# A change to a kernel

A Trainium2 kernel in raw Bass. Each change is traced through the code before it is run; then its result is given, and at the end why.

## The inputs

The reference program's inputs, by name, type and shape:

~~~text
r_price: float32 [2048]
r_x_cat: int32 [26, 2048]
L0_rec_emb_tables: float32 [26, 12500, 64]
L0_rec_Wp: float32 [1, 64]
L0_rec_bp: float32 [64]
L0_rec_W1: float32 [64, 128]
L0_rec_b1: float32 [128]
L0_rec_W2: float32 [128, 64]
L0_rec_b2: float32 [64]
L0_rec_Wt1: float32 [415, 256]
L0_rec_bt1: float32 [256]
L0_rec_Wt2: float32 [256, 1]
L0_rec_bt2: float32 [1]
~~~

## The kernel

This version passes the check below.

~~~python
from contextlib import ExitStack
import concourse.bass as bass
from concourse import mybir
FIELDS, VOCAB, BATCH, D = 26, 12500, 2048, 64
BM1, BM2, TM1 = 128, 64, 256
P = 128
TILES = BATCH // P
SLOTS = FIELDS + 1
PAD = 32
QUAD = 32
GROUP = P // QUAD
HALF = P // 2
UNITS = 2
UNIT = HALF // UNITS
GROUPS = HALF // GROUP
ROUNDS = 4
RG = GROUPS // ROUNDS
SLABS = -(-SLOTS // GROUP)
BANK = 512
CHUNKS = [(0, 8), (8, 16), (16, 24), (24, 26)]
WARM = {TILES - 2: (0, 12, 4, 1, 1), TILES - 1: (0, 7, 3, 1, 1)}
TO_GRAM, TO_TOP = 4, 5
NPAIR = SLOTS * (SLOTS - 1) // 2
ROW = FIELDS * D
WP, BP, B1, B2, BT1, WT2, BT2 = 0, 1, 2, 3, 4, 6, 8
CONSTS = 9
def rec_kernel(nc, price, x_cat, table, consts, w1, w2, wt1_pairs, wt1_dense, out):
    fp32, i32, u32 = mybir.dt.float32, mybir.dt.int32, mybir.dt.uint32
    ALU, ACT = mybir.AluOpType, mybir.ActivationFunctionType
    with ExitStack() as ctx:
        def sb(name, shape, dt=fp32):
            return ctx.enter_context(nc.sbuf_tensor(name, shape, dt))
        def pb(name, shape):
            return ctx.enter_context(nc.psum_tensor(name, shape, fp32))
        def sem(name):
            return ctx.enter_context(nc.semaphore(name))
        raw_idx = sb("raw_idx", [P, TILES * FIELDS], i32)
        field_base = sb("field_base", [P, FIELDS], i32)
        last_base = sb("last_base", [P, FIELDS], i32)
        wrap = sb("wrap", [P, TILES * FIELDS])
        wrapped = sb("wrapped", [P, TILES * FIELDS])
        clamped = sb("clamped", [P, TILES * FIELDS])
        row_idx = sb("row_idx", [P, TILES * FIELDS], u32)
        gathered = sb("gathered", [P, TILES * ROW])
        feats = sb("feats", [P, HALF, PAD])
        gram = sb("gram", [P, SLABS * P])
        ident = sb("ident", [P, P])
        price_bc = sb("price_bc", [P, BATCH])
        dense = sb("dense", [D, P])
        hidden = sb("hidden", [BM1, P])
        dense_out = sb("dense_out", [BM2, P])
        top = sb("top", [P, 2 * P])
        scores = sb("scores", [1, BATCH])
        consts_sb = sb("consts_sb", [P, CONSTS])
        w1_sb, w2_sb = sb("w1_sb", [D, BM1]), sb("w2_sb", [BM1, BM2])
        wt1p_sb, wt1d_sb = sb("wt1p_sb", [P, SLABS * TM1]), sb("wt1d_sb", [BM2, TM1])
        def const(col, part=slice(0, P)):
            return consts_sb[part, col:col + 1]
        ps_gram = [pb(f"ps_gram{i}", [P, 2 * BANK]) for i in range(2)]
        ps_trans = [pb(f"ps_trans{i}", [P, BANK]) for i in range(2)]
        ps_mlp = [pb(f"ps_mlp{i}", [P, BANK]) for i in range(2)]
        ps_top = [ps_mlp[m][:, 0:P] for m in range(2)]
        ps_hidden = ps_mlp[0][:, P:2 * P]
        ps_dense_out = ps_mlp[0][0:BM2, 2 * P:3 * P]
        ps_score = ps_mlp[1][0:1, P:2 * P]
        first_idx_loaded = sem("first_idx_loaded")
        idx_loaded = sem("idx_loaded")
        base_made = sem("base_made")
        idx_step = sem("idx_step")
        rows_made = sem("rows_made")
        small_loaded = sem("small_loaded")
        price_loaded = sem("price_loaded")
        pairs_loaded = sem("pairs_loaded")
        ident_zeroed = sem("ident_zeroed")
        ident_made = sem("ident_made")
        feats_zeroed = sem("feats_zeroed")
        chunk_gathered = [sem(f"chunk_gathered{c}") for c in range(len(CHUNKS))]
        chunk_transposed = [sem(f"chunk_transposed{c}") for c in range(len(CHUNKS))]
        trans_evac_dve = sem("trans_evac_dve")
        trans_evac_act = sem("trans_evac_act")
        dense_made = sem("dense_made")
        dense_slot_set = sem("dense_slot_set")
        hidden_summed = sem("hidden_summed")
        hidden_made = sem("hidden_made")
        dense_out_summed = sem("dense_out_summed")
        dense_out_made = sem("dense_out_made")
        gram_done = sem("gram_done")
        gram_evac_dve = sem("gram_evac_dve")
        gram_evac_act = sem("gram_evac_act")
        top_summed = [sem(f"top_summed{m}") for m in range(2)]
        top_made = sem("top_made")
        score_summed = sem("score_summed")
        score_stored = sem("score_stored")
        out_written = sem("out_written")
        rows = table.rearrange("f v d -> (f v) d")
        NC = len(CHUNKS)
        gram_to = gram[:, :].rearrange("p (j h g s) -> p h g j s", j=SLABS, h=2, g=GROUPS, s=GROUP)
        gram_from = [ps[:, :].rearrange("p (h g s j c) -> p h g s j c", h=2, g=RG, s=GROUP, j=PAD // GROUP, c=GROUP)
                     for ps in ps_gram]
        def evacuate_gram(copy, r, quads):
            last = None
            for s in quads:
                for c in range(GROUP):
                    last = copy(gram_to[QUAD * c:QUAD * (c + 1), :, RG * r:RG * (r + 1), :, s],
                                gram_from[r % 2][QUAD * s:QUAD * (s + 1), :, :, s, 0:SLABS, c])
            return last
        def evacuate_chunk(copy, c, q):
            f0, f1 = CHUNKS[c]
            n = (f1 - f0) // 2
            src = ps_trans[c % 2][:, 0:n * P].rearrange("p (k h b) -> p h b k", k=n, h=2)
            for h in range(2):
                last = copy(feats[D * h:D * (h + 1), :, 1 + f0 + q:f1 + q:2], src[D * q:D * (q + 1), h, :, :])
            return last
        def evacuate_unit_chunk(copy, c, kk):
            f0, f1 = CHUNKS[c]
            src = ps_trans[c % 2][:, :].rearrange("p (m q h b) -> p m q h b", m=BANK // P, q=2, h=2)
            for u in range(UNITS):
                slots = [s for s in range(f0 + kk, f1, 2) if s // (FIELDS // 2) == u]
                if not slots:
                    continue
                m0, n, f = (slots[0] - f0) // 2, len(slots), 1 + 2 * (slots[0] % (FIELDS // 2))
                for h in range(2):
                    dst = feats[D * h:D * (h + 1), UNIT * u:UNIT * (u + 1), f:f + 4 * n]
                    dst = dst.rearrange("p b (m r) -> p m r b", r=4)[:, :, 0:2, :]
                    last = copy(dst, src[D * kk:D * (kk + 1), m0:m0 + n, :, h, :])
            return last
        block = ctx.enter_context(nc.Block())
        @block.sync
        def _(sp):
            sp.dma_start(raw_idx[:, 0:FIELDS], x_cat[:, 0:FIELDS]).then_inc(first_idx_loaded, 16)
            sp.dma_start(raw_idx[:, FIELDS:], x_cat[:, FIELDS:]).then_inc(idx_loaded, 16)
            sp.dma_start(price_bc[:, :], price.rearrange("(o b) -> o b", o=1).to_broadcast([P, BATCH])).then_inc(price_loaded, 16)
            sp.dma_start(wt1p_sb[:, :], wt1_pairs).then_inc(pairs_loaded, 16)
            sp.wait_ge(score_stored, TILES + 1)
            sp.dma_start(out.rearrange("(o b) -> o b", o=1), scores[:, :]).then_inc(out_written, 16)
            sp.wait_ge(out_written, 16)
        @block.gpsimd
        def _(pool):
            pool.iota(field_base[:, :], pattern=[[VOCAB, FIELDS]], base=0, channel_multiplier=0).then_inc(base_made, 1)
            for q in range(2):
                pool.wait_ge(base_made, q + 1)
                pool.iota(last_base[HALF * q:HALF * (q + 1), :], pattern=[[0, UNITS], [2 * VOCAB, FIELDS // 2]],
                          base=q * VOCAB, channel_multiplier=0).then_inc(base_made, 1)
            pool.wait_ge(base_made, 3)
            pool.memset(ident[:, :], 0.0).then_inc(ident_zeroed, 1)
            pool.wait_ge(ident_zeroed, 1)
            pool.affine_select(out=ident[:, :], in_=ident[:, :], compare_op=ALU.not_equal, fill=1.0,
                               base=0, pattern=[[-1, P]], channel_multiplier=1).then_inc(ident_made, 1)
            for t in range(TILES):
                if t == 0:
                    pool.wait_ge(rows_made, 1)
                else:
                    pool.wait_ge(rows_made, 3)
                for c, (f0, f1) in enumerate(CHUNKS):
                    if t > 0:
                        pool.wait_ge(chunk_gathered[c], 16 * (f1 - f0) * t)
                    for f in range(f0, f1):
                        at = t * FIELDS + f
                        pool.indirect_dma_start(out=gathered[:, at * D:(at + 1) * D], out_offset=None, in_=rows,
                                                in_offset=bass.IndirectOffsetOnAxis(ap=row_idx[:, at:at + 1], axis=0))\
                            .then_inc(chunk_gathered[c], 16)
        @block.scalar
        def _(act):
            act.dma_start(consts_sb[:, :], consts).then_inc(small_loaded, 16)
            act.dma_start(w1_sb[:, :], w1).then_inc(small_loaded, 16)
            act.dma_start(w2_sb[:, :], w2).then_inc(small_loaded, 16)
            act.dma_start(wt1d_sb[:, :], wt1_dense).then_inc(small_loaded, 16)
            act.wait_ge(small_loaded, 16 * 4)
            act.wait_ge(price_loaded, 16)
            act.wait_ge(feats_zeroed, 1)
            act.sem_inc(trans_evac_act, 2)
            act.sem_inc(gram_evac_act, 2)
            act.sem_inc(score_stored, 1)
            def dense_features(dst, part, first, n, t):
                return nc.scalar.activation(dst, price_bc[part, t * P + first:t * P + first + n], ACT.Identity,
                                            bias=const(BP, part), scale=const(WP, part))
            def odd_fields(c, t, evacuate=evacuate_chunk):
                act.wait_ge(chunk_transposed[c], t + 1)
                evacuate(nc.scalar.copy, c, 1).then_inc(trans_evac_act, 1)
            def gram_round(r, t):
                act.wait_ge(gram_done, ROUNDS * t + r + 1)
                evacuate_gram(nc.scalar.copy, r, (2, 3)).then_inc(gram_evac_act, 1)
            def dense_parts(t):
                dense_features(dense[:, :], slice(0, D), 0, P, t).then_inc(dense_made, 1)
                dense_features(feats[0:D, :, 0], slice(0, D), 0, HALF, t).then_inc(dense_slot_set, 1)
                dense_features(feats[D:P, :, 0], slice(D, P), HALF, HALF, t).then_inc(dense_slot_set, 1)
            def hidden_relu(t):
                act.wait_ge(hidden_summed, t + 1)
                nc.scalar.activation(hidden[:, :], ps_hidden, ACT.Relu, bias=const(B1)).then_inc(hidden_made, 1)
            def dense_out_relu(t):
                act.wait_ge(dense_out_summed, t + 1)
                nc.scalar.activation(dense_out[:, :], ps_dense_out, ACT.Relu, bias=const(B2, slice(0, BM2)))\
                    .then_inc(dense_out_made, 1)
            def top_relu(t):
                act.wait_ge(top_summed[0], t + 1)
                nc.scalar.activation(top[:, 0:P], ps_top[0], ACT.Relu, bias=const(BT1)).then_inc(top_made, 1)
            def store_scores(t):
                act.wait_ge(score_summed, t + 1)
                nc.scalar.activation(scores[:, t * P:(t + 1) * P], ps_score, ACT.Identity,
                                     bias=const(BT2, slice(0, 1))).then_inc(score_stored, 1)
            def tile(t, first=False, next_evacuate=evacuate_chunk):
                dense_parts(t)
                odd_fields(1, t)
                hidden_relu(t)
                odd_fields(2, t)
                dense_out_relu(t)
                odd_fields(3, t)
                if not first:
                    store_scores(t - 1)
                for r in range(ROUNDS):
                    gram_round(r, t)
                odd_fields(0, t + 1, evacuate=next_evacuate)
                top_relu(t)
            odd_fields(0, 0)
            tile(0, first=True)
            for t in range(1, TILES - 2):
                tile(t)
            tile(TILES - 2, next_evacuate=evacuate_unit_chunk)
            t = TILES - 1
            dense_parts(t)
            odd_fields(1, t, evacuate_unit_chunk)
            hidden_relu(t)
            dense_out_relu(t)
            store_scores(t - 1)
            for r in range(ROUNDS // 2):
                gram_round(r, t)
            odd_fields(2, t, evacuate_unit_chunk)
            odd_fields(3, t, evacuate_unit_chunk)
            for r in range(ROUNDS // 2, ROUNDS):
                gram_round(r, t)
            top_relu(t)
            store_scores(t)
        @block.vector
        def _(dve):
            steps = [0]
            def step(instruction):
                instruction.then_inc(idx_step, 1)
                steps[0] += 1
                dve.wait_ge(idx_step, steps[0])
            def clamp(a, b):
                step(nc.vector.tensor_scalar(wrap[:, a:b], raw_idx[:, a:b], 0.0, float(VOCAB), ALU.is_lt, ALU.mult))
                step(nc.vector.tensor_tensor(wrapped[:, a:b], wrap[:, a:b], raw_idx[:, a:b], ALU.add))
                step(nc.vector.tensor_scalar(clamped[:, a:b], wrapped[:, a:b], 0.0, float(VOCAB - 1), ALU.max, ALU.min))
            dve.wait_ge(first_idx_loaded, 16)
            clamp(0, FIELDS)
            dve.wait_ge(base_made, 3)
            nc.vector.tensor_tensor(row_idx[:, 0:FIELDS], clamped[:, 0:FIELDS], field_base[:, :], ALU.add)\
                .then_inc(rows_made, 1)
            dve.wait_ge(idx_loaded, 16)
            clamp(FIELDS, TILES * FIELDS)
            a, b, e = FIELDS, (TILES - 1) * FIELDS, TILES * FIELDS
            nc.vector.tensor_tensor(row_idx[:, a:b].rearrange("p (t f) -> p t f", f=FIELDS),
                                    clamped[:, a:b].rearrange("p (t f) -> p t f", f=FIELDS),
                                    field_base[:, :].rearrange("p (o f) -> p o f", o=1)
                                    .to_broadcast([P, TILES - 2, FIELDS]), ALU.add).then_inc(rows_made, 1)
            nc.vector.tensor_tensor(row_idx[:, b:e], clamped[:, b:e], last_base[:, :], ALU.add)\
                .then_inc(rows_made, 1)
            nc.vector.memset(feats[:, :, :], 0.0).then_inc(feats_zeroed, 1)
            dve.wait_ge(feats_zeroed, 1)
            dve.wait_ge(small_loaded, 16 * 4)
            dve.sem_inc(trans_evac_dve, 2)
            dve.sem_inc(gram_evac_dve, 2)
            def even_fields(c, t, evacuate=evacuate_chunk):
                dve.wait_ge(chunk_transposed[c], t + 1)
                evacuate(nc.vector.tensor_copy, c, 0).then_inc(trans_evac_dve, 1)
            def gram_round(r, t):
                dve.wait_ge(gram_done, ROUNDS * t + r + 1)
                evacuate_gram(nc.vector.tensor_copy, r, (0, 1)).then_inc(gram_evac_dve, 1)
            def top_relu(t):
                dve.wait_ge(top_summed[1], t + 1)
                nc.vector.tensor_scalar(top[:, P:2 * P], ps_top[1], const(BT1 + 1), 0.0, ALU.add, ALU.max)\
                    .then_inc(top_made, 1)
            def tile(t, next_evacuate=evacuate_chunk):
                for c in range(1, NC):
                    even_fields(c, t)
                for r in range(ROUNDS):
                    gram_round(r, t)
                even_fields(0, t + 1, next_evacuate)
                top_relu(t)
            even_fields(0, 0)
            for t in range(TILES - 2):
                tile(t)
            tile(TILES - 2, evacuate_unit_chunk)
            t = TILES - 1
            even_fields(1, t, evacuate_unit_chunk)
            for r in range(ROUNDS // 2):
                gram_round(r, t)
            even_fields(2, t, evacuate_unit_chunk)
            even_fields(3, t, evacuate_unit_chunk)
            for r in range(ROUNDS // 2, ROUNDS):
                gram_round(r, t)
            top_relu(t)
        @block.tensor
        def _(pe):
            pe.wait_ge(ident_made, 1)
            pe.wait_ge(small_loaded, 16 * 4)
            pe.wait_ge(pairs_loaded, 16)
            def keep_warm(t, place, bank):
                if t in WARM and place > 0:
                    for _ in range(WARM[t][place - 1]):
                        nc.tensor.matmul(ps_trans[bank][:, 0:TM1], ident[:, :], wt1p_sb[:, 0:TM1], start=True, stop=True)
            def transpose_chunk(t, c):
                f0, f1 = CHUNKS[c]
                pe.wait_ge(trans_evac_dve, NC * t + c + 1)
                pe.wait_ge(trans_evac_act, NC * t + c + 1)
                keep_warm(t, c, c % 2)
                pe.wait_ge(chunk_gathered[c], 16 * (f1 - f0) * (t + 1))
                for k in range((f1 - f0) // 2):
                    f = f0 + 2 * k
                    last = nc.tensor.transpose(ps_trans[c % 2][:, k * P:(k + 1) * P],
                                               gathered[:, t * ROW + f * D:t * ROW + (f + 2) * D], ident[:, :])
                last.then_inc(chunk_transposed[c], 1)
            def hidden_layer(t):
                pe.wait_ge(dense_made, t + 1)
                nc.tensor.matmul(ps_hidden, w1_sb[:, :], dense[:, :], start=True, stop=True).then_inc(hidden_summed, 1)
            def dense_out_layer(t):
                pe.wait_ge(hidden_made, t + 1)
                nc.tensor.matmul(ps_dense_out, w2_sb[:, :], hidden[:, :], start=True, stop=True)\
                    .then_inc(dense_out_summed, 1)
            def gram_rounds(t, rounds, chunks):
                if chunks == NC and t in WARM:
                    pe.wait_ge(trans_evac_dve, NC * t + NC + 1)
                    pe.wait_ge(trans_evac_act, NC * t + NC + 1)
                    keep_warm(t, TO_GRAM, 0)
                pe.wait_ge(trans_evac_dve, NC * t + chunks + 2)
                pe.wait_ge(trans_evac_act, NC * t + chunks + 2)
                pe.wait_ge(dense_slot_set, 2 * t + 2)
                for r in rounds:
                    pe.wait_ge(gram_evac_dve, ROUNDS * t + r + 1)
                    pe.wait_ge(gram_evac_act, ROUNDS * t + r + 1)
                    for g in range(RG):
                        for h in range(2):
                            at = (RG * r + g) * GROUP
                            group = feats[D * h:D * (h + 1), at:at + GROUP, :].rearrange("p s j -> p (s j)")
                            last = nc.tensor.matmul(ps_gram[r % 2][:, h * BANK + g * P:h * BANK + (g + 1) * P],
                                                    group, group, start=True, stop=True)
                    last.then_inc(gram_done, 1)
            def top_layer(t):
                for m in range(2):
                    if m == 0:
                        pe.wait_ge(dense_out_made, t + 1)
                    else:
                        pe.wait_ge(score_stored, t + 1)
                    nc.tensor.matmul(ps_top[m], wt1d_sb[:, m * P:(m + 1) * P], dense_out[:, :], start=True, stop=False)
                    if m == 0:
                        keep_warm(t, TO_TOP, 1)
                        pe.wait_ge(gram_evac_dve, ROUNDS * t + ROUNDS + 2)
                        pe.wait_ge(gram_evac_act, ROUNDS * t + ROUNDS + 2)
                    for j in range(SLABS):
                        last = nc.tensor.matmul(ps_top[m], wt1p_sb[:, j * TM1 + m * P:j * TM1 + (m + 1) * P],
                                                gram[:, j * P:(j + 1) * P], start=False, stop=(j == SLABS - 1))
                    last.then_inc(top_summed[m], 1)
            def score(t):
                pe.wait_ge(top_made, 2 * t + 2)
                for m in range(2):
                    last = nc.tensor.matmul(ps_score, const(WT2 + m), top[:, m * P:(m + 1) * P],
                                            start=(m == 0), stop=(m == 1))
                last.then_inc(score_summed, 1)
            def tile(t, first=False):
                transpose_chunk(t, 1)
                if not first:
                    score(t - 1)
                hidden_layer(t)
                transpose_chunk(t, 2)
                dense_out_layer(t)
                transpose_chunk(t, 3)
                gram_rounds(t, range(ROUNDS), NC)
                transpose_chunk(t + 1, 0)
                top_layer(t)
            transpose_chunk(0, 0)
            tile(0, first=True)
            for t in range(1, TILES - 2):
                tile(t)
            tile(TILES - 2)
            t = TILES - 1
            transpose_chunk(t, 1)
            score(t - 1)
            hidden_layer(t)
            dense_out_layer(t)
            gram_rounds(t, range(ROUNDS // 2), 2)
            transpose_chunk(t, 2)
            transpose_chunk(t, 3)
            gram_rounds(t, range(ROUNDS // 2, ROUNDS), NC)
            top_layer(t)
            score(t)
def pair_places():
    slot = [f + 1 for f in range(FIELDS)] + [0]
    places = []
    for a in range(SLOTS):
        for b in range(a + 1, SLOTS):
            i, j = sorted((slot[a], slot[b]))
            places.append((QUAD * (j % GROUP) + i, j // GROUP))
    return places
def kernel(**inputs):
    import numpy as _np
    import concourse.bacc as _bacc
    from concourse import mybir as _mybir
    from concourse.bass_utils import run_bass_kernel_spmd as _run
    x = {k: _np.asarray(v) for k, v in inputs.items()}
    wt1 = x["L0_rec_Wt1"]
    at = _np.array(pair_places())
    pairs = _np.zeros((P, SLABS, TM1), wt1.dtype)
    pairs[at[:, 0], at[:, 1]] = wt1[:NPAIR]
    consts = _np.zeros((P, CONSTS), wt1.dtype)
    for half in (0, D):
        consts[half:half + D, WP] = x["L0_rec_Wp"][0]
        consts[half:half + D, BP] = x["L0_rec_bp"]
    consts[:BM1, B1] = x["L0_rec_b1"]
    consts[:BM2, B2] = x["L0_rec_b2"]
    consts[:, BT1:BT1 + 2] = x["L0_rec_bt1"].reshape(2, P).T
    consts[:, WT2:WT2 + 2] = x["L0_rec_Wt2"].reshape(2, P).T
    consts[0, BT2] = x["L0_rec_bt2"][0]
    cat = x["r_x_cat"].reshape(FIELDS, TILES, P)
    idx = cat.transpose(2, 1, 0).copy()
    idx[:, -1] = cat[:, -1].reshape(FIELDS // 2, 2, 2, UNITS, UNIT).transpose(1, 2, 4, 3, 0).reshape(P, FIELDS)
    idx = idx.reshape(P, TILES * FIELDS)
    laid = {
        "price": x["r_price"],
        "x_cat": idx,
        "table": x["L0_rec_emb_tables"],
        "consts": consts,
        "w1": x["L0_rec_W1"], "w2": x["L0_rec_W2"],
        "wt1_pairs": pairs.reshape(P, SLABS * TM1), "wt1_dense": wt1[NPAIR:],
    }
    nc = _bacc.Bacc("TRN2", target_bir_lowering=False, num_devices=1)
    arrays, args = {}, []
    for name, a in laid.items():
        a = _np.ascontiguousarray(a)
        arrays[f"in_{name}"] = a
        args.append(nc.dram_tensor(f"in_{name}", a.shape, _mybir.dt.from_np(a.dtype), kind="ExternalInput").ap())
    out = nc.dram_tensor("out_0", (BATCH,), _mybir.dt.float32, kind="ExternalOutput").ap()
    rec_kernel(nc, *args, out)
    r = _run(nc, [arrays], core_ids=[0])
    return r.results[0]["out_0"]
~~~

## The check

Each version is built for the chip and then run in the instruction-level simulator with its race detector on. The run must end, and the outputs must be finite and agree with the reference within bounds. A version can fail by a data race, a semaphore race, a deadlock, NaN or inf, wrong values, a read of memory that it has not written, or a refusal by the build. The simulator fills memory that was never written with NaN and refuses most reads of bytes that still belong to an earlier tile.

## Change 1, to the kernel above

~~~diff
--- before.py
+++ after.py
@@ -10,16 +10,20 @@
 QUAD = 32
 GROUP = P // QUAD
 HALF = P // 2
-UNITS = 2
-UNIT = HALF // UNITS
+UNITS = 4
+UNIT = P // UNITS
+SIDE = UNIT // 2
+COLS = FIELDS // UNITS
 GROUPS = HALF // GROUP
 ROUNDS = 4
 RG = GROUPS // ROUNDS
 SLABS = -(-SLOTS // GROUP)
 BANK = 512
 CHUNKS = [(0, 8), (8, 16), (16, 24), (24, 26)]
-WARM = {TILES - 2: (0, 12, 4, 1, 1), TILES - 1: (0, 7, 3, 1, 1)}
+WARM = {TILES - 2: (0, 12, 4, 1, 1), TILES - 1: (2, 6, 6, 1, 1)}
 TO_GRAM, TO_TOP = 4, 5
+UNIT_COLS = [[24 // UNITS * n + g for g in range(COLS)] + [24 + n // 2] * (n % 2 == 0) for n in range(UNITS)]
+EARLY = (UNITS - 1) * SIDE
 NPAIR = SLOTS * (SLOTS - 1) // 2
 ROW = FIELDS * D
 WP, BP, B1, B2, BT1, WT2, BT2 = 0, 1, 2, 3, 4, 6, 8
@@ -36,7 +40,6 @@
             return ctx.enter_context(nc.semaphore(name))
         raw_idx = sb("raw_idx", [P, TILES * FIELDS], i32)
         field_base = sb("field_base", [P, FIELDS], i32)
-        last_base = sb("last_base", [P, FIELDS], i32)
         wrap = sb("wrap", [P, TILES * FIELDS])
         wrapped = sb("wrapped", [P, TILES * FIELDS])
         clamped = sb("clamped", [P, TILES * FIELDS])
@@ -60,6 +63,10 @@
         ps_trans = [pb(f"ps_trans{i}", [P, BANK]) for i in range(2)]
         ps_mlp = [pb(f"ps_mlp{i}", [P, BANK]) for i in range(2)]
         ps_top = [ps_mlp[m][:, 0:P] for m in range(2)]
+        ps_top_parts = [ps_top[m].rearrange("p (h b) -> p h b", h=2) for m in range(2)]
+        top_parts = top[:, :].rearrange("p (m h b) -> p m h b", m=2, h=2)
+        gram_parts = gram[:, :].rearrange("p (j h b) -> p j h b", j=SLABS, h=2)
+        dense_out_parts = dense_out[:, :].rearrange("p (h b) -> p h b", h=2)
         ps_hidden = ps_mlp[0][:, P:2 * P]
         ps_dense_out = ps_mlp[0][0:BM2, 2 * P:3 * P]
         ps_score = ps_mlp[1][0:1, P:2 * P]
@@ -111,18 +118,19 @@
             for h in range(2):
                 last = copy(feats[D * h:D * (h + 1), :, 1 + f0 + q:f1 + q:2], src[D * q:D * (q + 1), h, :, :])
             return last
-        def evacuate_unit_chunk(copy, c, kk):
-            f0, f1 = CHUNKS[c]
-            src = ps_trans[c % 2][:, :].rearrange("p (m q h b) -> p m q h b", m=BANK // P, q=2, h=2)
-            for u in range(UNITS):
-                slots = [s for s in range(f0 + kk, f1, 2) if s // (FIELDS // 2) == u]
-                if not slots:
-                    continue
-                m0, n, f = (slots[0] - f0) // 2, len(slots), 1 + 2 * (slots[0] % (FIELDS // 2))
-                for h in range(2):
-                    dst = feats[D * h:D * (h + 1), UNIT * u:UNIT * (u + 1), f:f + 4 * n]
-                    dst = dst.rearrange("p b (m r) -> p m r b", r=4)[:, :, 0:2, :]
-                    last = copy(dst, src[D * kk:D * (kk + 1), m0:m0 + n, :, h, :])
+        def evacuate_unit(copy, n, kk):
+            src = ps_trans[n % 2][D * kk:D * (kk + 1), 0:COLS // 2 * P]
+            src = src.rearrange("p (m q h b) -> p h m q b", m=COLS // 2, q=UNITS, h=2)
+            for h in range(2):
+                dst = feats[D * h:D * (h + 1), SIDE * n:SIDE * (n + 1), 1:1 + 2 * UNITS * (COLS // 2)]
+                dst = dst.rearrange("p b (m k q) -> p k m q b", m=COLS // 2, k=2, q=UNITS)
+                last = copy(dst[:, kk], src[:, h])
+            if n % 2 == 0:
+                src = ps_trans[n % 2][0:D, COLS // 2 * P:(COLS // 2 + 1) * P]
+                src = src.rearrange("p (w e h b) -> p h w e b", w=2, e=2, h=2)
+                dst = feats[D * kk:D * (kk + 1), SIDE * n:SIDE * (n + 2), SLOTS - 2:SLOTS]
+                dst = dst.rearrange("p (w b) e -> p w e b", w=2)
+                last = copy(dst, src[:, kk])
             return last
         block = ctx.enter_context(nc.Block())
         @block.sync
@@ -137,20 +145,12 @@
         @block.gpsimd
         def _(pool):
             pool.iota(field_base[:, :], pattern=[[VOCAB, FIELDS]], base=0, channel_multiplier=0).then_inc(base_made, 1)
-            for q in range(2):
-                pool.wait_ge(base_made, q + 1)
-                pool.iota(last_base[HALF * q:HALF * (q + 1), :], pattern=[[0, UNITS], [2 * VOCAB, FIELDS // 2]],
-                          base=q * VOCAB, channel_multiplier=0).then_inc(base_made, 1)
-            pool.wait_ge(base_made, 3)
             pool.memset(ident[:, :], 0.0).then_inc(ident_zeroed, 1)
             pool.wait_ge(ident_zeroed, 1)
             pool.affine_select(out=ident[:, :], in_=ident[:, :], compare_op=ALU.not_equal, fill=1.0,
                                base=0, pattern=[[-1, P]], channel_multiplier=1).then_inc(ident_made, 1)
-            for t in range(TILES):
-                if t == 0:
-                    pool.wait_ge(rows_made, 1)
-                else:
-                    pool.wait_ge(rows_made, 3)
+            for t in range(TILES - 1):
+                pool.wait_ge(rows_made, 1 if t == 0 else 2)
                 for c, (f0, f1) in enumerate(CHUNKS):
                     if t > 0:
                         pool.wait_ge(chunk_gathered[c], 16 * (f1 - f0) * t)
@@ -159,6 +159,15 @@
                         pool.indirect_dma_start(out=gathered[:, at * D:(at + 1) * D], out_offset=None, in_=rows,
                                                 in_offset=bass.IndirectOffsetOnAxis(ap=row_idx[:, at:at + 1], axis=0))\
                             .then_inc(chunk_gathered[c], 16)
+            t = TILES - 1
+            pool.wait_ge(rows_made, 2 + 2 * UNITS)
+            for n in range(UNITS):
+                pool.wait_ge(chunk_gathered[n], 16 * (CHUNKS[n][1] - CHUNKS[n][0]) * t)
+                for col in UNIT_COLS[n]:
+                    at = t * FIELDS + col
+                    pool.indirect_dma_start(out=gathered[:, at * D:(at + 1) * D], out_offset=None, in_=rows,
+                                            in_offset=bass.IndirectOffsetOnAxis(ap=row_idx[:, at:at + 1], axis=0))\
+                        .then_inc(chunk_gathered[n], 16)
         @block.scalar
         def _(act):
             act.dma_start(consts_sb[:, :], consts).then_inc(small_loaded, 16)
@@ -177,6 +186,9 @@
             def odd_fields(c, t, evacuate=evacuate_chunk):
                 act.wait_ge(chunk_transposed[c], t + 1)
                 evacuate(nc.scalar.copy, c, 1).then_inc(trans_evac_act, 1)
+            def odd_unit(n, t):
+                act.wait_ge(chunk_transposed[n], t + 1)
+                evacuate_unit(nc.scalar.copy, n, 1).then_inc(trans_evac_act, 1)
             def gram_round(r, t):
                 act.wait_ge(gram_done, ROUNDS * t + r + 1)
                 evacuate_gram(nc.scalar.copy, r, (2, 3)).then_inc(gram_evac_act, 1)
@@ -191,6 +203,10 @@
                 act.wait_ge(dense_out_summed, t + 1)
                 nc.scalar.activation(dense_out[:, :], ps_dense_out, ACT.Relu, bias=const(B2, slice(0, BM2)))\
                     .then_inc(dense_out_made, 1)
+            def part_relu(t, part, n):
+                act.wait_ge(top_summed[0], t + 1 + n)
+                nc.scalar.activation(top_parts[:, 0, :, part], ps_top_parts[0][:, :, part], ACT.Relu, bias=const(BT1))\
+                    .then_inc(top_made, 1)
             def top_relu(t):
                 act.wait_ge(top_summed[0], t + 1)
                 nc.scalar.activation(top[:, 0:P], ps_top[0], ACT.Relu, bias=const(BT1)).then_inc(top_made, 1)
@@ -198,7 +214,7 @@
                 act.wait_ge(score_summed, t + 1)
                 nc.scalar.activation(scores[:, t * P:(t + 1) * P], ps_score, ACT.Identity,
                                      bias=const(BT2, slice(0, 1))).then_inc(score_stored, 1)
-            def tile(t, first=False, next_evacuate=evacuate_chunk):
+            def tile(t, first=False, next_fields=odd_fields):
                 dense_parts(t)
                 odd_fields(1, t)
                 hidden_relu(t)
@@ -209,26 +225,25 @@
                     store_scores(t - 1)
                 for r in range(ROUNDS):
                     gram_round(r, t)
-                odd_fields(0, t + 1, evacuate=next_evacuate)
+                next_fields(0, t + 1)
                 top_relu(t)
             odd_fields(0, 0)
             tile(0, first=True)
             for t in range(1, TILES - 2):
                 tile(t)
-            tile(TILES - 2, next_evacuate=evacuate_unit_chunk)
+            tile(TILES - 2, next_fields=odd_unit)
             t = TILES - 1
             dense_parts(t)
-            odd_fields(1, t, evacuate_unit_chunk)
             hidden_relu(t)
             dense_out_relu(t)
             store_scores(t - 1)
-            for r in range(ROUNDS // 2):
-                gram_round(r, t)
-            odd_fields(2, t, evacuate_unit_chunk)
-            odd_fields(3, t, evacuate_unit_chunk)
-            for r in range(ROUNDS // 2, ROUNDS):
-                gram_round(r, t)
-            top_relu(t)
+            gram_round(0, t)
+            for n in range(1, UNITS):
+                odd_unit(n, t)
+                if n == UNITS - 1:
+                    part_relu(t, slice(0, EARLY), 0)
+                gram_round(n, t)
+            part_relu(t, slice(EARLY, HALF), 1)
             store_scores(t)
         @block.vector
         def _(dve):
@@ -243,7 +258,7 @@
                 step(nc.vector.tensor_scalar(clamped[:, a:b], wrapped[:, a:b], 0.0, float(VOCAB - 1), ALU.max, ALU.min))
             dve.wait_ge(first_idx_loaded, 16)
             clamp(0, FIELDS)
-            dve.wait_ge(base_made, 3)
+            dve.wait_ge(base_made, 1)
             nc.vector.tensor_tensor(row_idx[:, 0:FIELDS], clamped[:, 0:FIELDS], field_base[:, :], ALU.add)\
                 .then_inc(rows_made, 1)
             dve.wait_ge(idx_loaded, 16)
@@ -253,8 +268,15 @@
                                     clamped[:, a:b].rearrange("p (t f) -> p t f", f=FIELDS),
                                     field_base[:, :].rearrange("p (o f) -> p o f", o=1)
                                     .to_broadcast([P, TILES - 2, FIELDS]), ALU.add).then_inc(rows_made, 1)
-            nc.vector.tensor_tensor(row_idx[:, b:e], clamped[:, b:e], last_base[:, :], ALU.add)\
-                .then_inc(rows_made, 1)
+            for q in range(UNITS):
+                part = slice(UNIT * q, UNIT * (q + 1))
+                base = field_base[part, 0:24].rearrange("p (o g q) -> p q o g", o=1, q=UNITS)[:, q]
+                nc.vector.tensor_tensor(row_idx[part, b:b + 24].rearrange("p (n g) -> p n g", n=UNITS),
+                                        clamped[part, b:b + 24].rearrange("p (n g) -> p n g", n=UNITS),
+                                        base.to_broadcast([UNIT, UNITS, COLS]), ALU.add).then_inc(rows_made, 1)
+                nc.vector.tensor_tensor(row_idx[part, b + 24:e], clamped[part, b + 24:e],
+                                        field_base[part, 24 + q % 2:25 + q % 2].to_broadcast([UNIT, 2]), ALU.add)\
+                    .then_inc(rows_made, 1)
             nc.vector.memset(feats[:, :, :], 0.0).then_inc(feats_zeroed, 1)
             dve.wait_ge(feats_zeroed, 1)
             dve.wait_ge(small_loaded, 16 * 4)
@@ -263,33 +285,38 @@
             def even_fields(c, t, evacuate=evacuate_chunk):
                 dve.wait_ge(chunk_transposed[c], t + 1)
                 evacuate(nc.vector.tensor_copy, c, 0).then_inc(trans_evac_dve, 1)
+            def even_unit(n, t):
+                dve.wait_ge(chunk_transposed[n], t + 1)
+                evacuate_unit(nc.vector.tensor_copy, n, 0).then_inc(trans_evac_dve, 1)
             def gram_round(r, t):
                 dve.wait_ge(gram_done, ROUNDS * t + r + 1)
                 evacuate_gram(nc.vector.tensor_copy, r, (0, 1)).then_inc(gram_evac_dve, 1)
+            def part_relu(t, part, n):
+                dve.wait_ge(top_summed[1], t + 1 + n)
+                nc.vector.tensor_scalar(top_parts[:, 1, :, part], ps_top_parts[1][:, :, part], const(BT1 + 1), 0.0,
+                                        ALU.add, ALU.max).then_inc(top_made, 1)
             def top_relu(t):
                 dve.wait_ge(top_summed[1], t + 1)
                 nc.vector.tensor_scalar(top[:, P:2 * P], ps_top[1], const(BT1 + 1), 0.0, ALU.add, ALU.max)\
                     .then_inc(top_made, 1)
-            def tile(t, next_evacuate=evacuate_chunk):
+            def tile(t, next_fields=even_fields):
                 for c in range(1, NC):
                     even_fields(c, t)
                 for r in range(ROUNDS):
                     gram_round(r, t)
-                even_fields(0, t + 1, next_evacuate)
+                next_fields(0, t + 1)
                 top_relu(t)
             even_fields(0, 0)
             for t in range(TILES - 2):
                 tile(t)
-            tile(TILES - 2, evacuate_unit_chunk)
+            tile(TILES - 2, next_fields=even_unit)
             t = TILES - 1
-            even_fields(1, t, evacuate_unit_chunk)
-            for r in range(ROUNDS // 2):
-                gram_round(r, t)
-            even_fields(2, t, evacuate_unit_chunk)
-            even_fields(3, t, evacuate_unit_chunk)
-            for r in range(ROUNDS // 2, ROUNDS):
-                gram_round(r, t)
-            top_relu(t)
+            gram_round(0, t)
+            for n in range(1, UNITS):
+                even_unit(n, t)
+                gram_round(n, t)
+            part_relu(t, slice(0, EARLY), 0)
+            part_relu(t, slice(EARLY, HALF), 1)
         @block.tensor
         def _(pe):
             pe.wait_ge(ident_made, 1)
@@ -310,6 +337,19 @@
                     last = nc.tensor.transpose(ps_trans[c % 2][:, k * P:(k + 1) * P],
                                                gathered[:, t * ROW + f * D:t * ROW + (f + 2) * D], ident[:, :])
                 last.then_inc(chunk_transposed[c], 1)
+            def transpose_unit(t, n):
+                pe.wait_ge(trans_evac_dve, NC * t + n + 1)
+                pe.wait_ge(trans_evac_act, NC * t + n + 1)
+                keep_warm(t, n, n % 2)
+                pe.wait_ge(chunk_gathered[n], 16 * ((CHUNKS[n][1] - CHUNKS[n][0]) * t + len(UNIT_COLS[n])))
+                for m in range(COLS // 2):
+                    at = (t * FIELDS + UNIT_COLS[n][2 * m]) * D
+                    last = nc.tensor.transpose(ps_trans[n % 2][:, m * P:(m + 1) * P], gathered[:, at:at + 2 * D], ident[:, :])
+                if n % 2 == 0:
+                    at = (t * FIELDS + UNIT_COLS[n][COLS]) * D
+                    last = nc.tensor.transpose(ps_trans[n % 2][0:D, COLS // 2 * P:(COLS // 2 + 1) * P],
+                                               gathered[:, at:at + D], ident[:, :])
+                last.then_inc(chunk_transposed[n], 1)
             def hidden_layer(t):
                 pe.wait_ge(dense_made, t + 1)
                 nc.tensor.matmul(ps_hidden, w1_sb[:, :], dense[:, :], start=True, stop=True).then_inc(hidden_summed, 1)
@@ -318,10 +358,11 @@
                 nc.tensor.matmul(ps_dense_out, w2_sb[:, :], hidden[:, :], start=True, stop=True)\
                     .then_inc(dense_out_summed, 1)
             def gram_rounds(t, rounds, chunks):
-                if chunks == NC and t in WARM:
-                    pe.wait_ge(trans_evac_dve, NC * t + NC + 1)
-                    pe.wait_ge(trans_evac_act, NC * t + NC + 1)
-                    keep_warm(t, TO_GRAM, 0)
+                if t in WARM:
+                    pe.wait_ge(trans_evac_dve, NC * t + chunks + 1)
+                    pe.wait_ge(trans_evac_act, NC * t + chunks + 1)
+                    if chunks == NC:
+                        keep_warm(t, TO_GRAM, 0)
                 pe.wait_ge(trans_evac_dve, NC * t + chunks + 2)
                 pe.wait_ge(trans_evac_act, NC * t + chunks + 2)
                 pe.wait_ge(dense_slot_set, 2 * t + 2)
@@ -350,13 +391,26 @@
                         last = nc.tensor.matmul(ps_top[m], wt1p_sb[:, j * TM1 + m * P:j * TM1 + (m + 1) * P],
                                                 gram[:, j * P:(j + 1) * P], start=False, stop=(j == SLABS - 1))
                     last.then_inc(top_summed[m], 1)
+            def top_part(t, m, part, rounds):
+                if m == 0:
+                    pe.wait_ge(dense_out_made, t + 1)
+                else:
+                    pe.wait_ge(score_stored, t + 1)
+                to = ps_top_parts[m][:, :, part]
+                nc.tensor.matmul(to, wt1d_sb[:, m * P:(m + 1) * P], dense_out_parts[:, :, part], start=True, stop=False)
+                pe.wait_ge(gram_evac_dve, ROUNDS * t + rounds + 2)
+                pe.wait_ge(gram_evac_act, ROUNDS * t + rounds + 2)
+                for j in range(SLABS):
+                    last = nc.tensor.matmul(to, wt1p_sb[:, j * TM1 + m * P:j * TM1 + (m + 1) * P], gram_parts[:, j, :, part],
+                                            start=False, stop=(j == SLABS - 1))
+                last.then_inc(top_summed[m], 1)
             def score(t):
-                pe.wait_ge(top_made, 2 * t + 2)
+                pe.wait_ge(top_made, 2 * t + (4 if t == TILES - 1 else 2))
                 for m in range(2):
                     last = nc.tensor.matmul(ps_score, const(WT2 + m), top[:, m * P:(m + 1) * P],
                                             start=(m == 0), stop=(m == 1))
                 last.then_inc(score_summed, 1)
-            def tile(t, first=False):
+            def tile(t, first=False, next_transpose=transpose_chunk):
                 transpose_chunk(t, 1)
                 if not first:
                     score(t - 1)
@@ -365,23 +419,26 @@
                 dense_out_layer(t)
                 transpose_chunk(t, 3)
                 gram_rounds(t, range(ROUNDS), NC)
-                transpose_chunk(t + 1, 0)
+                next_transpose(t + 1, 0)
                 top_layer(t)
             transpose_chunk(0, 0)
             tile(0, first=True)
             for t in range(1, TILES - 2):
                 tile(t)
-            tile(TILES - 2)
+            tile(TILES - 2, next_transpose=transpose_unit)
             t = TILES - 1
-            transpose_chunk(t, 1)
             score(t - 1)
             hidden_layer(t)
             dense_out_layer(t)
-            gram_rounds(t, range(ROUNDS // 2), 2)
-            transpose_chunk(t, 2)
-            transpose_chunk(t, 3)
-            gram_rounds(t, range(ROUNDS // 2, ROUNDS), NC)
-            top_layer(t)
+            gram_rounds(t, (0,), 1)
+            for n in range(1, UNITS):
+                if n == UNITS - 1:
+                    top_part(t, 0, slice(0, EARLY), n)
+                transpose_unit(t, n)
+                gram_rounds(t, (n,), n + 1)
+            top_part(t, 1, slice(0, EARLY), UNITS - 1)
+            for m in range(2):
+                top_part(t, m, slice(EARLY, HALF), UNITS)
             score(t)
 def pair_places():
     slot = [f + 1 for f in range(FIELDS)] + [0]
@@ -412,7 +469,9 @@
     consts[0, BT2] = x["L0_rec_bt2"][0]
     cat = x["r_x_cat"].reshape(FIELDS, TILES, P)
     idx = cat.transpose(2, 1, 0).copy()
-    idx[:, -1] = cat[:, -1].reshape(FIELDS // 2, 2, 2, UNITS, UNIT).transpose(1, 2, 4, 3, 0).reshape(P, FIELDS)
+    last = cat[:, -1].reshape(FIELDS, 2, UNITS, SIDE)
+    idx[:, -1, 0:24] = last[0:24].reshape(COLS, UNITS, 2, UNITS, SIDE).transpose(1, 2, 4, 3, 0).reshape(P, 24)
+    idx[:, -1, 24:] = last[24:].reshape(2, 2, 2, 2, SIDE).transpose(3, 0, 1, 4, 2).reshape(P, 2)
     idx = idx.reshape(P, TILES * FIELDS)
     laid = {
         "price": x["r_price"],
~~~

### Trace

1. The hunks, in order.
- Constants: `UNITS` 4, `UNIT` 32, `SIDE` 16, `COLS` 6, `EARLY` 48; `UNIT_COLS` = [0-5, 24], [6-11], [12-17, 25], [18-23]; new `WARM[15]`.
- `last_base` removed.
- Views `ps_top_parts`, `top_parts`, `gram_parts`, `dense_out_parts` split 128 columns into (h, 64).
- `evacuate_unit`: `ps_trans[n % 2]` to `feats`.
- Pool: two iotas and their `base_made` waits go; tile 15 gathers per unit; `rows_made`, `chunk_gathered`.
- ACT: `odd_unit`, `part_relu` (bank `ps_mlp[0]`), new tile-15 order.
- DVE: `base_made` 1; eight `row_idx` adds; `even_unit`, `part_relu` (bank `ps_mlp[1]`).
- PE: `transpose_unit`, `gram_rounds` waits, `top_part`, `score` wait, new order.
- Host: new index layout for tile 15.

2. Index semaphores. One iota remains, and DVE waits `base_made` 1. `rows_made` counts 1 (tile 0), 2 (tiles 1-14), then 8 more, total 10. All come from DVE, whose queue the Trainium skill (PSUM — Partial Sum Buffer) calls strict FIFO. Pool waits 1, 2 and `2 + 2 * UNITS` = 10. The counts agree. In each new add both SBUF inputs use `part`, so they start in the same quadrant.

3. Index layout. Host: `last[0:24]` is (g, q, h, n, b), transposed to (q, h, b, n, g). Partition = 32q + 16h + b, column = 6n + g, field = 4g + q. `base` picks `field_base[part, 4g + q]` for g = 0..5, which matches. Tail: (e, h, w', w, b) goes to partition (w, e, h, b) and column w'. Quadrant q = 2w + e, and the base is field `24 + q % 2` = 24 + e. That also matches.

4. Evacuation addresses. Transpose m covers columns g = 2m, 2m+1, so PSUM partitions 64k..64k+63 hold g = 2m + k. The destination slot is 1 + 8m + 4k + q = 1 + field, slots 1..24, samples 16n..16n+15. The tail transpose takes [128, 64] to partitions 0:64, columns 384:512, inside the 512-column bank. Its copy fills slots 25 and 26 for samples 16n..16n+31, so n = 0 and n = 2 cover 0..63. Slots 1..26 of the samples that round r reads (16r..16r+15) are written by unit r or earlier. Both APs have three free dims.

5. Who reads the tail block? The main copy slices `ps_trans[n % 2][D * kk:D * (kk + 1), ...]`: DVE takes quadrants 0-1 and ACT quadrants 2-3. The tail source is `ps_trans[n % 2][0:D, COLS // 2 * P:(COLS // 2 + 1) * P]` for both values of kk.
- For n = 0, `even_unit` and `odd_unit` both wait only for `chunk_transposed[0]` ≥ 16.
- DVE then issues three copies on partitions 0:64 of `ps_trans[0]`. ACT's third copy reads partitions 0:64 of the same bank.
- No semaphore passes between DVE and ACT here.
The Trainium skill (PSUM — Partial Sum Buffer) states that two engines on one bank and quadrant collide, a ScalarE read against a VectorE read included, even at disjoint columns. The removed `evacuate_unit_chunk` sliced every source by kk. This is an unordered same-bank pair at n = 0, and it recurs at n = 2.

6. Gather and transpose counts, t = 15. PE waits `chunk_gathered[n]` ≥ 16·(120+7) = 2032, 16·126 = 2016, 2032, and 16·(30+6) = 576. These equal the totals that pool issues, so each wait needs every DMA. `trans_evac_*` starts at 2, and unit n brings it to 63 + n. `transpose_unit(15, n)` waits 61 + n, which is the evacuation two back, the last reader of bank n % 2. `keep_warm` comes after that wait. `gram_rounds(t, (n,), n + 1)` waits 62 + n and then 63 + n, which is unit n itself. `keep_warm(t, TO_GRAM, 0)` follows 65, unit 2, the last reader of bank 0.

7. `feats` and `gram` overwrites. Unit n's evacuation waits for a transpose issued after round n−1 (for n = 0, after tile 14's rounds), and both engines have already waited on the matching `gram_done`. Column b of `gram_parts` is 4g + s, so rounds 0-2 fill 0:48. `gram_evac_*` reaches 63 + r after round r. The early parts wait 60 + 3 + 2 = 65 (round 2), and the late parts wait 66 (round 3). Round 3 writes b = 48:64, disjoint from the early read.

8. Deadlock? ACT runs `gram_round(2)`, `odd_unit(3)`, then `part_relu` early on `top_summed[0]` ≥ 16. PE's `top_part(t, 0, early)` needs only round 2 on both engines and precedes `transpose_unit(3)`. DVE's relus come last, on `top_summed[1]` 16 and 17. `top_made` is 30 after tile 14, plus 4 = 34 = `2 * t + 4`. No cycle appears.

9. Bank `ps_mlp[0]`. The early write follows `dense_out_made` ≥ 16, which closes ACT's read of `ps_dense_out`. ACT's early `part_relu` reads `ps_top_parts[0][:, :, 0:48]` on all 128 partitions, after `odd_unit(3)`. Is PE's late write ordered after that read?
- `top_part(t, 0, late)` waits `dense_out_made` ≥ 16, already met, and issues the `start=True` matmul into `[:, :, 48:64]` of the same bank.
- The newest ACT signals PE has seen are `trans_evac_act` 66 (`odd_unit(3)`), `gram_evac_act` 65 and `score_stored` 16. All come from instructions before the relu.
- The wait for `gram_evac_act` ≥ 66 stands after that first matmul.
The PE write and the ACT read share the bank and its quadrants with nothing between them.

10. Bank `ps_mlp[1]`. DVE's early `part_relu` comes after `gram_round(3)` and `top_summed[1]` ≥ 16. `top_part(t, 1, late)` waits `score_stored` ≥ 16 and `gram_evac_dve` ≥ 66, both raised before that relu. `top_made` is first waited on in `score(t)`. All eight late matmuls are therefore unordered against the DVE read. Both sides are released by round 3's evacuation, with only the seven late m = 0 matmuls ahead of PE's accumulation, so overlap is likely.

11. Written-bits. The late `start=True` clears the bank's bits only after the early group's last matmul. The data stays, so the values are not harmed by this. `score(t)` writes `ps_score` after `top_made` 34, behind both DVE reads.

12. Weighing. Indices, counts and layout check out, and no refusal, deadlock or wrong value was found. Three unordered same-bank pairs remain on every schedule. The first met is the DVE/ACT read pair on `ps_trans[0]`, partitions 0:64 (step 5). Next are PE write against ACT read on `ps_mlp[0]` (step 9) and PE write against DVE read on `ps_mlp[1]` (step 10). The byte ranges are disjoint, so a detector that tracked only bytes would let the version through; the check counts bank conflicts as races. The forecast is a data race by PSUM bank conflict.

Verdict before the run: it fails with a data race (chance of passing: 14 in 100).

### Result

The version failed with a data race.

~~~text
PsumBankConflict: PSUM bank conflict (core 0): Activation READ(ps_trans0) and the earlier DVE READ(ps_trans0) both use PSUM bank 4, partitions 0-31, and nothing orders them: the earlier instruction is DVE instruction #634 and engine Activation is only synchronized with DVE instructions through #615.
Prior Instruction I-3134 : DVE TensorCopy out=[dt.float32@feats_set+25:[[2048, 64], [512, 2], [1, 2], [32, 16]]] in=[dt.float32@ps_trans0_set+384:[[512, 64], [32, 4], [1, 16]]]  update:S[trans_evac_dve]++1
Current Instruction I-2287 : ACT TensorCopy out=[dt.float32@feats_set+131097:[[2048, 64], [512, 2], [1, 2], [32, 16]]] in=[dt.float32@ps_trans0_set+400:[[512, 64], [32, 4], [1, 16]]]  update:S[trans_evac_act]++1
~~~

## Trying a fix

Step 5 found this. ACT's I-2287 is unit 0's tail copy at ps_trans0+400; DVE's #634, I-3134, is its twin at +384. ACT knows DVE only through #615. One engine must read the tail. Steps 9 and 10 name the same slip in ps_mlp, so both are mended.

~~~diff
--- before.py
+++ after.py
@@ -126,10 +126,11 @@
                 dst = dst.rearrange("p b (m k q) -> p k m q b", m=COLS // 2, k=2, q=UNITS)
                 last = copy(dst[:, kk], src[:, h])
-            if n % 2 == 0:
+            if n % 2 == 0 and kk == 0:
                 src = ps_trans[n % 2][0:D, COLS // 2 * P:(COLS // 2 + 1) * P]
                 src = src.rearrange("p (w e h b) -> p h w e b", w=2, e=2, h=2)
-                dst = feats[D * kk:D * (kk + 1), SIDE * n:SIDE * (n + 2), SLOTS - 2:SLOTS]
-                dst = dst.rearrange("p (w b) e -> p w e b", w=2)
-                last = copy(dst, src[:, kk])
+                for h in range(2):
+                    dst = feats[D * h:D * (h + 1), SIDE * n:SIDE * (n + 2), SLOTS - 2:SLOTS]
+                    dst = dst.rearrange("p (w b) e -> p w e b", w=2)
+                    last = copy(dst, src[:, h])
             return last
         block = ctx.enter_context(nc.Block())
@@ -438,4 +439,5 @@
                 gram_rounds(t, (n,), n + 1)
             top_part(t, 1, slice(0, EARLY), UNITS - 1)
+            pe.wait_ge(top_made, 2 * t + 2)
             for m in range(2):
                 top_part(t, m, slice(EARLY, HALF), UNITS)
~~~

DVE alone now reads the tail in quadrants 0-1, while ACT keeps quadrants 2-3; both feats halves are still filled, in slots ACT leaves alone. top_made 32 is 30 plus the two early relus. The late relus need later matmuls, so they cannot supply it, and neither early relu needs those matmuls, so no cycle forms. The final 34 stands. The remaining risk is a hidden third fault in layout or values. Chance of passing: 88 in 100.

The patched version passed the check.

The run confirms that the patched version passes as a whole; it was not run on a chip. No run tested the added wait alone. The patch cures the fault, but "One engine must read the tail" overstates: a semaphore between DVE and ACT would also do. It gives up sharing the tail between two engines, and the overlap of the late sums with the early relus. For m = 0 the shared `top_made` wait also includes DVE's relu, more order than `ps_mlp[0]` needs.

## Why change 1 failed

The rule comes from the message and agrees with the Trainium skill (PSUM — Partial Sum Buffer): two engines may not touch one bank and quadrant unordered, reads against reads included. Before the change, `evacuate_unit_chunk` sliced every source as `src[D * kk:D * (kk + 1), ...]`, which kept DVE and ACT in different quadrants. A chip could be harmed too: by that page, reads that overlap in time raise `PSUM_COLLISION` and mostly return wrong data.

The trace in hindsight. Step 5 decided it, and its finding holds at unit 0, where the run stopped.

The result settles the doubt of step 12: the check counts a bank conflict at disjoint columns.

Steps 9 and 10 named late `top_part` writes against the early relus in `ps_mlp[0]` and `ps_mlp[1]`. The failing run stopped before them, and the patched version orders both pairs with one wait on `top_made`, so neither was seen to fail in a run. The recurrence at n = 2 was likewise never reached unpatched; the edit to `evacuate_unit` covers it.

To carry over. When two engines split the evacuation of one PSUM bank by partition half, check that every added copy takes its PSUM source from its own engine's quadrants, or is ordered by a semaphore against the other engine's accesses to the quadrants it shares. Slicing by column or by destination does not separate two readers of one bank and quadrant.
